# A change to a kernel

A Trainium2 kernel in raw Bass. Each change is traced through the code before it is run; then its result is given, and at the end why.

## The inputs

From the reference program:

~~~python
kernel_name = 'mk_cond_seq_d2_seqx_r8_58cd03'
~~~

The reference program's inputs, by name, type and shape:

~~~text
x: float32 [2, 512, 128]
cond_1024: float32 [2, 128]
L0_cond_ln1_g: float32 [128]
L0_cond_ln1_b: float32 [128]
L0_cond_ln2_g: float32 [128]
L0_cond_ln2_b: float32 [128]
L0_cond_ada_w: float32 [128, 768]
L0_cond_ada_b: float32 [768]
L0_cond_grid_wq: float32 [128, 128]
L0_cond_grid_wk: float32 [128, 128]
L0_cond_grid_wv: float32 [128, 128]
L0_cond_grid_wo: float32 [128, 128]
L0_cond_reg_wq: float32 [128, 128]
L0_cond_reg_wk: float32 [128, 128]
L0_cond_reg_wv: float32 [128, 128]
L0_cond_reg_wo: float32 [128, 128]
L0_cond_ent_wq: float32 [128, 128]
L0_cond_ent_wk: float32 [128, 128]
L0_cond_ent_wv: float32 [128, 128]
L0_cond_ent_wo: float32 [128, 128]
L0_cond_sem_wq: float32 [128, 128]
L0_cond_sem_wk: float32 [128, 128]
L0_cond_sem_wv: float32 [128, 128]
L0_cond_sem_wo: float32 [128, 128]
L0_cond_fus_wg: float32 [512, 4]
L0_cond_fus_bg: float32 [4]
L0_cond_fus_wo: float32 [128, 128]
L0_cond_ffn_w1: float32 [128, 512]
L0_cond_ffn_w2: float32 [512, 128]
L0_cond_ffn_w3: float32 [128, 512]
L1_cond_norm_g: float32 [128]
L1_cond_norm_b: float32 [128]
L1_cond_Wq: float32 [128, 128]
L1_cond_bq: float32 [128]
L1_cond_Wk: float32 [128, 128]
L1_cond_bk: float32 [128]
L1_cond_Wv: float32 [128, 128]
L1_cond_bv: float32 [128]
L1_cond_emb_W: float32 [128, 256]
L1_cond_emb_b: float32 [256]
L1_cond_sn_g: float32 [128]
L1_cond_sn_b: float32 [128]
L1_cond_out_W: float32 [128, 128]
L1_cond_out_b: float32 [128]
~~~

## The kernel

This version passes the check below. Parts that the changes do not touch are left out, as marked.

~~~python
from contextlib import ExitStack
import concourse.bass as bass
from concourse import mybir
F32 = mybir.dt.float32
BF16 = mybir.dt.bfloat16
ALU = mybir.AluOpType
ACT = mybir.ActivationFunctionType
AX = mybir.AxisListType
P = 128
B, S, D = 2, 512, 128
T = B * S
NT = T // P
QT = S // P
H, DH = 16, 8
G = 4
NG = H // G
F = 512
FT = F // P
SCALE = 1.0 / DH ** 0.5
TERMS = 6
DATA = TERMS * DH
HALF = P // 2
BIAS = 3 * QT
MROW = DATA + BIAS
PARTS = 3
CROWS = HALF - DATA
OUTS = 16 * 2 * 3
LOADS = 16 * 2 * 2
STEPS = 2 * B * NG
VW = 32
WARM = 15
WARM_S = 20
T_AT = (5, 7, 9, 11)
O_AT = (10, 11)
BULK = 112
HEADS = (1, 0, 3, 2)
LOC_SOFT = 4
WO_EVAC = 11
MT_EVAC = 17
C_GAIN, C_BIAS, C_NG, C_NB, C_BK, C_COND, C_ADA, C_END = 0, 3, 6, 7, 8, 9, 11, 17
A_W, A_ID, A_GW, A_HM, A_LM, A_END = (C_END + n for n in (0, 768, 896, 1152, 1280, 1304))
R_G, R_BQ, R_BV, R_OB, R_COND, R_FB, R_END = 0, 256, 384, 512, 640, 896, 900
W_WO, W_FWO, W_FWG, W_W1, W_W3, W_W2, W_QV, W_K, W_OUT, W_END = (
    0, 512, 640, 656, 1168, 1680, 2192, 2448, 2576, 2704)
def program(nc, x, pk_a, pk_b, pk_c, rows, cst_bf, stk_c, out):
    ctx = ExitStack()
    with ctx:
        def sb(name, shape, dt=F32):
            return ctx.enter_context(nc.sbuf_tensor(name, shape, dt))
        def sem(name):
            return ctx.enter_context(nc.semaphore(name))
        qk_dram = [[nc.dram_tensor(f"qk_{t}{s}", [B * NG, G, DH, TERMS, S], BF16).ap() for s in "kq"] for t in "gs"]
        x_sb = sb("x_sb", [P, NT, D])
        pa = sb("pa", [P, A_END])
        wb = sb("wb", [P, 1536])
        wc = sb("wc", [P, W_END])
        rw = sb("rw", [P, R_END])
        cb = sb("cb", [P, 6 * P], BF16)
        stk = sb("stk", [P, 4, 2, G // 2, S], BF16)
        nxb = sb("nx", [P, B, S])
        nxs = sb("nxs", [P, B, S])
        vc = sb("vc", [P, 2, B * NG, QT, G * DH])
        vb = sb("vb", [P, 4, QT, G, VW])
        prod = sb("prod", [P, 5 * NT * D])
        parts_mem = sb("parts", [P, 4, 3, B, S], BF16)
        kv = sb("kv", [P, 5, 2, NT, D])
        ql = sb("ql", [P, 2, NT, D])
        o_sb = sb("o_sb", [P, 2, QT, B * NG + 1, G * DH])
        oev = sb("oev", [P, S])
        mneg = sb("mneg", [P, 2, G * QT])
        mres = sb("mres", [P, 2, G * QT])
        mprt = sb("mprt", [P, 2, QT, G, PARTS], BF16)
        mrow = sb("mrow", [G * 3, 2, S], BF16)
        orec = sb("orec", [P, QT * G])
        mv = sb("mv", [P, 4, NT, 2])
        bst = sb("bst", [P, NT, 6])
        rstd = sb("rstd", [P, 4, NT])
        mhalf = sb("mhalf", [P, NT])
        sil = sb("sil", [P, 4, B])
        silb = sb("silb", [P, B, P])
        ada = sb("ada", [P, 6, B])
        ga = sb("ga", [P, 3, B])
        ba = sb("ba", [P, 3, B])
        gr = sb("gr", [P, B, 2 * D])
        ls = sb("ls", [P, 5 * NT * H])
        lsm = sb("lsm", [P, 2, NT * H])
        wop = sb("wop", [P, B, 4, D + 4])
        a_buf = parts_mem[:, :, :, :, :].rearrange("p a b c d -> p (a b c d)")[:, 0:8192].bitcast(F32) \
            .rearrange("p (n g s) -> p n g s", n=2, g=G)
        kvf = kv[:, :, :, :, :].rearrange("p a b c d -> p (a b c d)")
        resid = [kvf[:, S * k:S * (k + 1)] for k in range(3)]
        xh1 = kvf[:, 2048:3072].rearrange("p (t d) -> p t d", t=NT)
        pv = prod[:, :].rearrange("p (n t d) -> p n t d", n=5, t=NT)
        o_loc = pv[:, 1:4:2]
        woT_sb = oev[:, :].rearrange("p (i c) -> p i c", i=4)
        ident = pa[:, A_ID:A_ID + P]
        hmask = pa[:, A_HM:A_HM + P]
        lmask = pa[:, A_LM:A_LM + 3 * NT]
        ident_b = cb[:, 0:P]
        def ident_h(half, f):
            return cb[HALF * half:HALF * (half + 1), P * (2 + f):P * (3 + f)]
        def diag_h(half, f):
            return cb[HALF * half:HALF * (half + 1), P * (4 + f):P * (5 + f)]
        oT_sb = kvf[:, 0:2048].rearrange("p (n i c) -> p n i c", n=QT, i=4)
        xh = kvf[:, 2048:3072].rearrange("p (t d) -> p t d", t=NT)
        nT = kvf[:, 3072:4096].rearrange("p (b s) -> p b s", b=B)
        th = kvf[:, 4096:5120].rearrange("p (n s) -> p n s", n=2)
        hv = kvf[:, 5120:6144].rearrange("p (n s) -> p n s", n=2)
        q_sb = kvf[:, 6144:7168].rearrange("p (t d) -> p t d", t=NT)
        v_sb = kvf[:, 7168:8192].rearrange("p (t d) -> p t d", t=NT)
        ctx_sb = kvf[:, 8192:8448].rearrange("p (b d) -> p b d", b=B)
        kx = kvf[:, 8448:9472].rearrange("p (b s) -> p b s", b=B)
        u_sb = a_buf.rearrange("p n g s -> p (n g s)").rearrange("p (f b s) -> p f b s", f=FT, b=B)
        kt_sb = prod[:, 0:1024].rearrange("p (t d) -> p t d", t=NT)
        qT_sb = prod[:, 1024:2048].rearrange("p (b s) -> p b s", b=B)
        hT = prod[:, 2048:3072].rearrange("p (b s) -> p b s", b=B)
        t4 = prod[:, 3072:4096].rearrange("p (b s) -> p b s", b=B)
        xgb = prod[:, 4096:5120].rearrange("p (t d) -> p t d", t=NT)
        small = ql[:, 0].rearrange("p t d -> p (t d)")
        gate = small[:, 0:32].rearrange("p (k j c) -> p k j c", k=NT // 2, j=2)
        gate_r = small[:, 32:48].rearrange("p (k n j) -> p k n j", k=NT // 2, n=2)
        gate_3 = small[:, 48:80].rearrange("p (k j c) -> p k j c", k=NT // 2, j=2)
        qmx = small[:, 96:224].rearrange("p (b c) -> p b c", b=B)
        qsm = small[:, 224:352].rearrange("p (b c) -> p b c", b=B)
        ksm = small[:, 352:368].rearrange("p (b c) -> p b c", b=B)
        cgb = small[:, 368:624].rearrange("p (b d) -> p b d", b=B)
        cgh = small[:, 624:880].rearrange("p (b d) -> p b d", b=B)
        OUT_BANKS = ((0, 1, 7), (2, 3, 4), (0, 1, 6), (0, 1, 7))
        OW = D + 4
        LAST = ((0, 1, 7), (2, 3, 4))
        ps = ctx.enter_context(nc.psum_tensor("ps", [P, 8, 512], F32))
        def bank(i):
            return ps[:, i, :]
        names = """warm_in warmed x0_in x1_in pa_in pg_in wqk_in wb_in wo_in wc_in rg_in rw_in cb_in cst_in grid0_out sem0_out
          grid1_out sem1_out kv_moved out_done dve_chain act_chain gp_chain tanh_c siluT silb_ready ada_mm gr_mm ga_ready gr_ready var1 rstd1 xh1_ready xT1
          nx_ready nxs_ready qk_mm part1 resid1 part2 part3 tok_mm tok_act ones_set
          primed s_ready s_max split_step m_split mt_ready mt_evac st_ready st_free a_free o_evac ot_ready o_norm o_rec
          loc_scores loc_max loc_soft loc_exp loc_sum loc_inv loc_out
          woT woT_sb fold_mm fold_sb oT oT_sb p_mm logits gate_exp x1_step
          var2 rstd2 xh2_ready xT2 nx2 h_mm h_tanh h_v u_ready y_mm x2_done
          var3 rstd3 xh3_ready xT3 nx3 qv_mm k_mm q_max qv_ready q_exp k_max k_exp kt_mm kt_sb ctx_mm ctx_sb qT qT_sb
          yl_mm var4 rstd4 xh4_ready xT4 h4 h4_tanh u4 z_mm o_ready gb_ready""".split()
        sm = {n: sem(n) for n in names}
        load_done = [sem(f"load_done{u}") for u in range(4)]
        v_done = [sem(f"v_done{u}") for u in range(4)]
        m_done = [[sem(f"m_done{u}_{p}") for p in range(2)] for u in range(4)]
        def chainer(eng, s):
            count = [0]
            def link(ins):
                count[0] += 1
                ins.then_inc(s, 1)
                eng.wait_ge(s, count[0])
            return link
        block = ctx.enter_context(nc.Block())
        qk_out = [[sm["grid0_out"], sm["grid1_out"]], [sm["sem0_out"], sm["sem1_out"]]]
        @block.sync
        def _(sp):
            xs = x.rearrange("b (t p) d -> b p t d", p=P)
            sp.dma_start(x_sb[:, 0:QT, :], xs[0]).then_inc(sm["x0_in"], 16)
            sp.dma_start(pa[:, 0:A_GW], pk_a[:, 0:A_GW]).then_inc(sm["pa_in"], 16)
            sp.dma_start(wb[:, 0:512], pk_b[:, 0:512]).then_inc(sm["wqk_in"], 16)
            sp.dma_start(x_sb[:, QT:NT, :], xs[1]).then_inc(sm["x1_in"], 16)
            sp.dma_start(wb[:, 512:1536], pk_b[:, 512:1536]).then_inc(sm["wb_in"], 16)
            sp.dma_start(cb[:, :], cst_bf).then_inc(sm["cb_in"], 16)
            sp.dma_start(pa[:, A_GW:A_END], pk_a[:, A_GW:A_END]).then_inc(sm["pg_in"], 16)
            sp.dma_start(rw[:, R_G:R_BQ], rows[:, R_G:R_BQ]).then_inc(sm["rg_in"], 16)
            stk_r = stk[:, :, :, :, :].rearrange("r a b c d -> r (a b c d)")
            for half in range(2):
                sp.dma_start(stk_r[HALF * half + DATA:HALF * (half + 1), :], stk_c).then_inc(sm["cst_in"], 16)
            def parts_out(i):
                b, n = i // 4, i % 4
                ty, side = n // 2, n % 2
                dst = qk_dram[ty][side].rearrange("(b g) h d j q -> b (g h d) j q", b=B)[b]
                runs = ((5, 1, 0), (3, 2, 0), (0, 3, 0)) if side else ((0, 3, 0), (3, 2, 1), (5, 1, 2))
                for k, (j0, c, first) in enumerate(runs):
                    sp.wait_ge(sm[f"part{k + 1}"], i + 1)
                    src = parts_mem[:, n, first:first + (c if side else 1), b, :]
                    sp.dma_start(dst[:, j0:j0 + c, :], src if side else src.broadcast_to([P, c, S])) \
                        .then_inc(qk_out[ty][b], 16)
            def load(u, bg):
                for side in range(2):
                    src = qk_dram[u % 2][side].rearrange("n (p s) d j q -> n s (d j) p q", s=2)
                    for half in range(2):
                        sp.dma_start(stk[HALF * half:HALF * half + DATA, u, side, :, :], src[bg, half]) \
                            .then_inc(load_done[u], 16)
            def max_rows(step):
                u = step % 4
                sp.wait_ge(sm["mt_evac"], step + 1)
                for h in HEADS:
                    at = HALF * (h % 2) + MROW
                    sp.dma_start(stk[at:at + PARTS, u, 1, h // 2, :],
                                 mrow[PARTS * h:PARTS * (h + 1), u % 2, :]).then_inc(m_done[u][h // 2], 16)
            def neighbours():
                sp.wait_ge(sm["tok_act"], 3 * NT)
                for slot, to, at, edge, tile_to, tile_at in ((0, 1, 0, 0, 1, 0), (2, 0, 1, P - 1, 0, 1)):
                    far = P - 1 - edge
                    end = (NT - 1) * (edge > 0)
                    for dst, src in ((kv[to:to + BULK, slot], kv[at:at + BULK, 1]),
                                     (kv[to + BULK:to + P - 1, slot], kv[at + BULK:at + P - 1, 1]),
                                     (kv[edge:edge + 1, slot, :, tile_to:tile_to + NT - 1],
                                      kv[far:far + 1, 1, :, tile_at:tile_at + NT - 1]),
                                     (kv[edge:edge + 1, slot, :, end], kv[edge:edge + 1, 1, :, end])):
                        sp.dma_start(dst, src).then_inc(sm["kv_moved"], 16)
# ... lines 204 to 236 left out
            def inv_std(k, eps, t0, t1, var, ready):
                gp.wait_ge(*var)
                link(gp.tensor_scalar(rstd[:, k, t0:t1], mv[:, k, t0:t1, 1], eps, None, ALU.add))
                gp.tensor_tensor(rstd[:, k, t0:t1], rstd[:, k, t0:t1], mhalf[:, t0:t1], ALU.pow).then_inc(ready, 1)
# ... lines 241 to 253 left out
            def spread_v(n):
                u, bg = n % 4, n // 2
                gp.tensor_copy(vb[:, u, :, :, 0:DH].rearrange("p k h c -> p k h c"),
                               vc[:, u % 2, bg].rearrange("p k (h c) -> p k h c", h=G)).then_inc(v_done[u], 1)
# ... lines 258 to 279 left out
            def local_products(n0, n1):
                for n in range(n0, n1):
                    ins = gp.tensor_tensor(pv[:, n], kv[:, n, 0], ql[:, 0 if n < 3 else 1], ALU.mult)
                link(ins)
            def local_halve(n0, n1, w):
                g = slice(n0 * NT * H, n1 * NT * H)
                link(gp.tensor_tensor(pg[:, g, 0:w], pg[:, g, 0:w], pg[:, g, w:2 * w], ALU.add))
            def local_weights(n):
                w = ls[:, n * NT * H:(n + 1) * NT * H].unsqueeze(2).broadcast_to([P, NT * H, DH])
                link(gp.tensor_tensor(pv[:, n].rearrange("p t (h d) -> p (t h) d", d=DH),
                                      kv[:, n, 1].rearrange("p t (h d) -> p (t h) d", d=DH), w, ALU.mult))
# ... lines 291 to 350 left out
        def max_evac(act, step, par):
            act.wait_ge(sm["mt_ready"], step + 1)
            act.activation(mrow[:, par, :], bank(7)[0:3 * G, 0:S // 2].bitcast(BF16), ACT.Copy).then_inc(sm["mt_evac"], 1)
        @block.scalar
        def _(act):
# ... lines 356 to 359 left out
            def nx1(b):
                act.wait_ge(sm["xT1"], b + 1)
                act.activation(nxb[:, b, :], bank(b), ACT.Identity, scale=ga[:, 0, b:b + 1],
                               bias=ba[:, 0, b:b + 1]).then_inc(sm["nx_ready"], 1)
# ... lines 364 to 387 left out
            for j in range(NT, 3 * NT):
# ... lines 389 to 393 left out
                else:
                    act.activation(kv[:, 4, :, j - 2 * NT, :], src[:, 0:256].rearrange("p (a d) -> p a d", a=2), ACT.Copy) \
                        .then_inc(sm["tok_act"], 1)
                if j == WO_EVAC:
                    act.wait_ge(sm["woT"], 1)
                    act.activation(woT_sb, bank(7).rearrange("p (i c) -> p i c", i=4), ACT.Copy).then_inc(sm["woT_sb"], 1)
                if j == MT_EVAC:
                    max_evac(act, 0, 0)
            def o_evac(n):
                act.wait_ge(sm["a_free"], 4 * n + 2)
                act.wait_ge(sm["ot_ready"], n + 1)
                act.activation(oev[:, :], bank(6), ACT.Copy).then_inc(sm["o_evac"], 1)
            def step(n):
                for kt in range(QT):
                    act.wait_ge(sm["a_free"], 4 * n + kt + 1)
                    for p in range(2):
                        act.wait_ge(sm["st_ready"], 8 * n + 2 * kt + p + 1)
                        act.activation(a_buf[:, kt % 2, 2 * p:2 * p + 2, :], ps[:, 2 + 2 * p:4 + 2 * p, :], ACT.Exp) \
                            .then_inc(sm["st_free"], 1)
                        if kt == 0 and p == 1:
                            o_evac(n)
                        if kt == 1 and p == 0 and n + 1 < STEPS:
                            max_evac(act, n + 1, (n + 1) % 2)
                    if n == LOC_SOFT + 2 and kt == 0:
                        act.wait_ge(sm["loc_soft"], 1)
                        act.activation(ls[:, :], ls[:, :], ACT.Exp).then_inc(sm["loc_exp"], 1)
                    if n == STEPS - 1 and kt == 3:
                        gate_exp(0)
            def gate_exp(k):
                act.wait_ge(sm["logits"], k + 1)
                act.activation(gate[:, k], gate[:, k], ACT.Exp).then_inc(sm["gate_exp"], 1)
# ... lines 425 to 430 left out
            def nx2(b):
                act.wait_ge(sm["xT2"], b + 1)
                act.activation(nT[:, b, :], bank((5, 0)[b]), ACT.Identity, scale=ga[:, 1, b:b + 1],
                               bias=ba[:, 1, b:b + 1]).then_inc(sm["nx2"], 1)
            def h_tanh(b, f):
                n = FT * b + f
                act.wait_ge(sm["h_mm"], 2 * n + 1)
                if n >= 2:
                    act.wait_ge(sm["h_v"], n - 1)
                act.activation(th[:, n % 2], bank(2 + 2 * (n % 2)), ACT.Tanh, scale=0.5).then_inc(sm["h_tanh"], 1)
            def nx3(b):
                act.wait_ge(sm["xT3"], b + 1)
                act.activation(nT[:, b, :], bank(LAST[b][0]), ACT.Identity, scale=pa[:, C_NG:C_NG + 1],
                               bias=pa[:, C_NB:C_NB + 1]).then_inc(sm["nx3"], 1)
            def k_exp(b):
                act.wait_ge(sm["k_max"], b + 1)
                act.activation(kx[:, b, :], bank(LAST[b][2]), ACT.Exp, bias=ksm[:, b, 2:3],
                               accum_out=ksm[:, b, 3:4]).then_inc(sm["k_exp"], 1)
            def q_exp(b):
                act.wait_ge(sm["q_max"], b + 1)
                qb = q_sb[:, QT * b:QT * (b + 1), :]
                act.activation(qb, qb, ACT.Exp).then_inc(sm["q_exp"], 1)
            def k_copy(b):
                act.wait_ge(sm["kt_mm"], b + 1)
                act.activation(kt_sb[:, QT * b:QT * (b + 1), :], bank(LAST[b][2]).rearrange("p (t d) -> p t d", t=QT),
                               ACT.Copy).then_inc(sm["kt_sb"], 1)
            def q_copy(b):
                act.wait_ge(sm["qT"], b + 1)
                act.activation(qT_sb[:, b, :], bank(LAST[b][0]), ACT.Copy).then_inc(sm["qT_sb"], 1)
            def h4(b):
                act.wait_ge(sm["xT4"], b + 1)
                act.activation(hT[:, b, :], bank(LAST[b][0]), ACT.Identity, scale=ga[:, 2, b:b + 1],
                               bias=ba[:, 2, b:b + 1]).then_inc(sm["h4"], 1)
                act.wait_ge(sm["h4"], b + 1)
                act.activation(t4[:, b, :], hT[:, b, :], ACT.Tanh, scale=0.5).then_inc(sm["h4_tanh"], 1)
            def o_copy(t):
                act.wait_ge(sm["oT"], t + 1)
                act.activation(oT_sb[:, t % QT], bank(5 + t % 2 * 2).rearrange("p (i c) -> p i c", i=4), ACT.Copy) \
                    .then_inc(sm["oT_sb"], 1)
            gate_exp(1)
            o_copy(4)
            o_copy(5)
            o_copy(6)
            o_copy(7)
            nx2(0)
            gate_exp(2)
            h_tanh(0, 0)
            h_tanh(0, 1)
            gate_exp(3)
            h_tanh(0, 2)
            h_tanh(0, 3)
            nx2(1)
            h_tanh(1, 0)
            h_tanh(1, 1)
            nx3(0)
            h_tanh(1, 2)
            h_tanh(1, 3)
            k_exp(0)
            k_copy(0)
            q_exp(0)
            q_copy(0)
            nx3(1)
            k_exp(1)
            k_copy(1)
            h4(0)
            q_exp(1)
            q_copy(1)
            h4(1)
        @block.vector
        def _(dve):
            link = chainer(dve, sm["dve_chain"])
            def normalise(k, t, dst, src):
                return dve.tensor_scalar(dst, src, mv[:, k, t, 0:1], rstd[:, k, t:t + 1], ALU.subtract, ALU.mult)
            dve.memset(parts_mem[:, 0, 0, 0, :], 0.0).then_inc(sm["warm_in"], 1)
            def stats1(b):
                dve.wait_ge(sm[f"x{b}_in"], 16)
                for t in range(QT * b, QT * (b + 1)):
                    ins = dve.bn_stats(bst[:, t, :], x_sb[:, t, :])
                link(ins)
                for t in range(QT * b, QT * (b + 1)):
                    ins = dve.bn_aggr(mv[:, 0, t, :], bst[:, t, :])
                ins.then_inc(sm["var1"], 1)
            stats1(0)
            dve.wait_ge(sm["tanh_c"], 1)
            link(dve.scalar_tensor_tensor(sil[:, 1, :], sil[:, 0, :], 1.0, pa[:, C_COND:C_COND + B], ALU.add, ALU.mult))
            dve.tensor_scalar(sil[:, 2, :], sil[:, 1, :], 0.5, None, ALU.mult).then_inc(sm["siluT"], 1)
            dve.wait_ge(sm["var1"], 1)
            dve.wait_ge(sm["rstd1"], 1)
            for t in range(QT):
                normalise(0, t, xh1[:, t, :], x_sb[:, t, :]).then_inc(sm["xh1_ready"], 1)
            dve.wait_ge(sm["ada_mm"], 1)
            link(dve.tensor_tensor(ada[:, :, :], bank(2)[:, 0:12].rearrange("p (j b) -> p j b", b=B),
                                   pa[:, C_ADA:C_ADA + 6].unsqueeze(2).broadcast_to([P, 6, B]), ALU.add))
            sc = ada[:, 0:3, :]
            dve.scalar_tensor_tensor(ga[:, :, :], sc, 1.0,
                                     pa[:, C_GAIN:C_GAIN + 3].unsqueeze(2).broadcast_to([P, 3, B]), ALU.add, ALU.mult)
            link(dve.scalar_tensor_tensor(ba[:, :, :], sc, 1.0,
                                          pa[:, C_BIAS:C_BIAS + 3].unsqueeze(2).broadcast_to([P, 3, B]), ALU.add, ALU.mult))
            dve.tensor_tensor(ba[:, :, :], ba[:, :, :], ada[:, 3:6, :], ALU.add).then_inc(sm["ga_ready"], 1)
            stats1(1)
            for i in range(9):
                if i < 8:
                    b, n = i // 4, i % 4
                    dve.wait_ge(sm["part1"], i + 1)
                    if i >= 3:
                        dve.wait_ge(sm["part3"], i - 2)
                    dve.scalar_tensor_tensor(resid[i % 3], bank(4 + n), SCALE if n % 2 else 1.0, parts_mem[:, n, 0, b, :],
                                             ALU.mult, ALU.subtract).then_inc(sm["resid1"], 1)
                if i >= 1:
                    b, n = (i - 1) // 4, (i - 1) % 4
                    dve.wait_ge(sm["resid1"], i)
                    dve.wait_ge(sm["part2"], i)
                    dve.tensor_tensor(parts_mem[:, n, 2, b, :], resid[(i - 1) % 3], parts_mem[:, n, 1, b, :], ALU.subtract) \
                        .then_inc(sm["part3"], 1)
            def row_max(step, r):
                if r == 0 and step >= 2:
                    dve.wait_ge(sm["m_split"], step - 1)
                dve.wait_ge(sm["s_ready"], 16 * step + r + 1)
                dve.tensor_reduce(mneg[:, step % 2, r:r + 1], bank(r % 2), AX.X, ALU.max, negate=True) \
                    .then_inc(sm["s_max"], 1)
            def o_inv(n):
                t7 = bank(7).rearrange("p (n c) -> p n c", c=VW)
                dve.wait_ge(sm["ot_ready"], n + 2)
                dve.reciprocal(orec[:, :].unsqueeze(2), t7[:, :, DH:DH + 1]).then_inc(sm["o_rec"], 1)
            def o_norm(n, ty, slot):
                t4d = bank(7).rearrange("p (q h c) -> p q h c", q=QT, c=VW)
                dve.wait_ge(sm["o_rec"], n + 1)
                dst = o_sb[:, ty, :, slot, :].rearrange("p q (h d) -> p q h d", d=DH)
                inv = orec[:, :].rearrange("p (q h) -> p q h", q=QT).unsqueeze(3).broadcast_to([P, QT, G, DH])
                dve.tensor_tensor(dst, t4d[:, :, :, 0:DH], inv, ALU.mult).then_inc(sm["o_norm"], 1)
            def fold(k):
                i, n, bk = ((0, 3, 6), (3, 1, 7))[k // 3]
                src = bank(bk)[:, 0:n * (D + 4)].rearrange("p (i c) -> p i c", i=n)
                b = k % 3
                if k == 0:
                    dve.wait_ge(sm["fold_mm"], 1)
                if b < B:
                    dve.tensor_tensor(wop[:, b, i:i + n, 0:D], src[:, :, 0:D],
                                      gr[:, b:b + 1, 0:D].broadcast_to([P, n, D]), ALU.mult)
                else:
                    ins = dve.tensor_copy(wop[:, :, i:i + n, D:D + 4],
                                          src[:, :, D:D + 4].unsqueeze(1).broadcast_to([P, B, n, 4]))
                if k == 5:
                    ins.then_inc(sm["fold_sb"], 1)
                    dve.wait_ge(sm["fold_sb"], 1)
                    dve.memset(bank(6), 1.0).then_inc(sm["primed"], 1)
            def gate_rows():
                dve.wait_ge(sm["gr_mm"], 1)
                dve.wait_ge(sm["rg_in"], 16)
                link(dve.tensor_tensor(gr[:, :, :], bank(6).rearrange("p (b c) -> p b c", b=B),
                                       rw[:, R_G:R_G + 256].unsqueeze(1).broadcast_to([P, B, 256]), ALU.add))
                dve.tensor_scalar(gr[:, :, D:2 * D], gr[:, :, D:2 * D], 0.5, None, ALU.mult).then_inc(sm["gr_ready"], 1)
            for step in range(2):
                for r in range(4 * G):
                    row_max(step, r)
                    if step == 0 and r == 1:
                        gate_rows()
                    if step == 1 and 4 <= r < 10:
                        fold(r - 4)
            def step_max(n):
                ahead = n + 2 < STEPS
                for r in range(4 * G):
                    if ahead:
                        row_max(n + 2, r)
                    if r == 8:
                        o_inv(n)
                    if r == 9:
                        o_norm(n, (n + 1) % 2, (n + 1) // 2)
                    if n == LOC_SOFT and r == 3:
                        dve.wait_ge(sm["loc_scores"], 1)
                        link(dve.tensor_tensor(lsm[:, :, :], l5[:, 0:4:3, :], l5[:, 1:5:3, :], ALU.max))
                        dve.tensor_tensor(lsm[:, 0, :], lsm[:, 0, :], l5[:, 2, :], ALU.max).then_inc(sm["loc_max"], 1)
                    if n == LOC_SOFT + 5 and r == 3:
                        dve.wait_ge(sm["loc_sum"], 1)
                        dve.reciprocal(lsm[:, :, :], lsm[:, :, :]).then_inc(sm["loc_inv"], 1)
                    if n == STEPS - 2 and r in T_AT:
                        t = T_AT.index(r)
                        dve.wait_ge(sm["oT"], t + 1)
                        dve.tensor_copy(oT_sb[:, t], bank(t % 2).rearrange("p (i c) -> p i c", i=4)) \
                            .then_inc(sm["oT_sb"], 1)
            def gate_logits(k):
                g, g3 = gate[:, k], gate_3[:, k]
                b0, _, b3 = OUT_BANKS[k]
                dve.wait_ge(sm["p_mm"], 2 * (k + 1))
                first3 = ps[:, b0:b0 + 2, 0:3 * OW].rearrange("p j (i c) -> p j c i", i=3)
                fourth = bank(b3)[:, 0:2 * OW].rearrange("p (j c) -> p j c", j=2)
                dve.tensor_reduce(g, first3[:, :, D:OW, :], AX.X, ALU.add)
                link(dve.tensor_tensor(g3, fourth[:, :, D:OW], rw[:, R_FB:R_FB + 4].unsqueeze(1).broadcast_to([P, 2, 4]),
                                       ALU.add))
                link(dve.tensor_tensor(g, g, g3, ALU.add))
                link(dve.tensor_reduce(gate_r[:, k, 0], g, AX.X, ALU.max))
                dve.tensor_tensor(g, g, gate_r[:, k, 0].unsqueeze(2).broadcast_to([P, 2, 4]), ALU.subtract) \
                    .then_inc(sm["logits"], 1)
            def x1_pair(k):
                g = gate[:, k]
                dve.wait_ge(sm["gate_exp"], k + 1)
                link(dve.tensor_reduce(gate_r[:, k, 1], g, AX.X, ALU.add))
                link(dve.reciprocal(gate_r[:, k, 1], gate_r[:, k, 1]))
                link(dve.tensor_tensor(g, g, gate_r[:, k, 1].unsqueeze(2).broadcast_to([P, 2, 4]), ALU.mult))
                for m in range(8):
                    j, i = m % 2, m // 2
                    t = 2 * k + j
                    if m >= 2:
                        dve.wait_ge(sm["x1_step"], 8 * k + m - 1)
                    src = bank(OUT_BANKS[k][j])[:, OW * i:OW * i + D] if i < 3 else \
                        bank(OUT_BANKS[k][2])[:, OW * j:OW * j + D]
                    dve.scalar_tensor_tensor(x_sb[:, t, :], src, g[:, j, i:i + 1], x_sb[:, t, :], ALU.mult, ALU.add) \
                        .then_inc(sm["x1_step"], 1)
            def norm_stats(k, b, src, ready, done=0):
                for t in range(done, QT):
                    ins = dve.bn_stats(bst[:, QT * b + t, :], src[:, t, :])
                link(ins)
                for t in range(QT):
                    ins = dve.bn_aggr(mv[:, k, QT * b + t, :], bst[:, QT * b + t, :])
                ins.then_inc(ready, 1)
            def xhat(k, b, src, var, inv, ready):
                dve.wait_ge(inv, b + 1)
                dve.wait_ge(var, b + 1)
                for t in range(QT):
                    normalise(k, QT * b + t, xh[:, QT * b + t, :], src[:, t, :]).then_inc(ready, 1)
            def tiles(b):
                return x_sb[:, QT * b:QT * (b + 1), :]
            def early_stats2(b):
                dve.wait_ge(sm["x1_step"], 16 * b + 8)
                for t in range(2):
                    dve.bn_stats(bst[:, QT * b + t, :], tiles(b)[:, t, :])
            def stats2(b):
                dve.wait_ge(sm["x1_step"], 16 * (b + 1))
                norm_stats(1, b, tiles(b), sm["var2"], done=2)
            def xh2(b):
                xhat(1, b, tiles(b), sm["var2"], sm["rstd2"], sm["xh2_ready"])
            l5 = ls[:, :].rearrange("p (n c) -> p n c", n=5)
            for n in range(STEPS):
                step_max(n)
            def ffn(b, f):
                n = FT * b + f
                dve.wait_ge(sm["h_tanh"], n + 1)
                dve.scalar_tensor_tensor(hv[:, n % 2], th[:, n % 2], 1.0, bank(2 + 2 * (n % 2)), ALU.add, ALU.mult) \
                    .then_inc(sm["h_v"], 1)
                dve.wait_ge(sm["h_v"], n + 1)
                dve.wait_ge(sm["h_mm"], 2 * n + 2)
                dve.tensor_tensor(u_sb[:, f, b, :], hv[:, n % 2], bank(3 + 2 * (n % 2)), ALU.mult).then_inc(sm["u_ready"], 1)
            def x2(b):
                dve.wait_ge(sm["y_mm"], b + 1)
                hb = xh[:, QT * b:QT * (b + 1), :]
                link(dve.tensor_tensor(hb, bank(6).rearrange("p (t d) -> p t d", t=QT),
                                       gr[:, b:b + 1, D:2 * D].broadcast_to([P, QT, D]), ALU.mult))
                dve.tensor_tensor(tiles(b), tiles(b), hb, ALU.add).then_inc(sm["x2_done"], 1)
                dve.wait_ge(sm["x2_done"], b + 1)
                norm_stats(2, b, tiles(b), sm["var3"])
            def xh3(b):
                xhat(2, b, tiles(b), sm["var3"], sm["rstd3"], sm["xh3_ready"])
            def k_max(b):
                k = ksm[:, b, :]
                dve.wait_ge(sm["k_mm"], b + 1)
                link(dve.tensor_reduce(k[:, 0:1], bank(LAST[b][2]), AX.X, ALU.max))
                link(dve.tensor_tensor(k[:, 1:2], k[:, 0:1], pa[:, C_BK:C_BK + 1], ALU.add))
                dve.tensor_tensor(k[:, 2:3], pa[:, C_BK:C_BK + 1], k[:, 1:2], ALU.subtract).then_inc(sm["k_max"], 1)
            def heads(b):
                return q_sb[:, QT * b:QT * (b + 1), :].rearrange("p t (h d) -> p (t h) d", d=DH)
            def q_max(b):
                dve.wait_ge(sm["qv_mm"], b + 1)
                x0 = LAST[b][0]
                qv = ps[:, x0:x0 + 2, :].rearrange("p n (t c) -> p (n t) c", t=2)
                link(dve.tensor_tensor(q_sb[:, QT * b:QT * (b + 1), :], qv[:, :, 0:D],
                                       rw[:, R_BQ:R_BQ + P].unsqueeze(1).broadcast_to([P, QT, D]), ALU.add))
                link(dve.tensor_reduce(qmx[:, b, :], heads(b), AX.X, ALU.max))
                dve.tensor_tensor(heads(b), heads(b), qmx[:, b, :].unsqueeze(2).broadcast_to([P, QT * H, DH]), ALU.subtract) \
                    .then_inc(sm["q_max"], 1)
                dve.tensor_tensor(v_sb[:, QT * b:QT * (b + 1), :], qv[:, :, D:2 * D],
                                  rw[:, R_BV:R_BV + P].unsqueeze(1).broadcast_to([P, QT, D]), ALU.add) \
                    .then_inc(sm["qv_ready"], 1)
            def q_sums(b):
                dve.wait_ge(sm["q_exp"], b + 1)
                link(dve.tensor_reduce(qsm[:, b, :], heads(b), AX.X, ALU.add))
                link(dve.reciprocal(qsm[:, b, :], qsm[:, b, :]))
            def context(b):
                dve.wait_ge(sm["k_exp"], b + 1)
                link(dve.reciprocal(ksm[:, b, 4:5], ksm[:, b, 3:4]))
                dve.wait_ge(sm["ctx_mm"], b + 1)
                dve.scalar_tensor_tensor(ctx_sb[:, b, :], bank(LAST[b][1])[:, 0:D], ksm[:, b, 4:5], hmask,
                                         ALU.mult, ALU.mult).then_inc(sm["ctx_sb"], 1)
            def stats4(b):
                dve.wait_ge(sm["yl_mm"], b + 1)
                yb = xh[:, QT * b:QT * (b + 1), :]
                link(dve.tensor_tensor(yb.rearrange("p t (h d) -> p (t h) d", d=DH),
                                       bank(LAST[b][2]).rearrange("p (g d) -> p g d", d=DH),
                                       qsm[:, b, :].unsqueeze(2).broadcast_to([P, QT * H, DH]), ALU.mult))
                norm_stats(3, b, yb, sm["var4"])
            def xh4(b):
                xhat(3, b, xh[:, QT * b:QT * (b + 1), :], sm["var4"], sm["rstd4"], sm["xh4_ready"])
            def silu4(b):
                dve.wait_ge(sm["h4_tanh"], b + 1)
                dve.scalar_tensor_tensor(t4[:, b, :], t4[:, b, :], 1.0, hT[:, b, :], ALU.add, ALU.mult) \
                    .then_inc(sm["u4"], 1)
            def result(b):
                dve.wait_ge(sm["gb_ready"], b + 1)
                for half in range(2):
                    t = slice(QT * b + 2 * half, QT * b + 2 * half + 2)
                    dve.wait_ge(sm["z_mm"], 2 * b + half + 1)
                    z = bank(LAST[b][1 - half])[:, 0:2 * D].rearrange("p (t d) -> p t d", t=2)
                    ins = dve.tensor_tensor(xh[:, t, :], z, cgh[:, b:b + 1, :].broadcast_to([P, 2, D]), ALU.mult)
                link(ins)
                for half in range(2):
                    t = slice(QT * b + 2 * half, QT * b + 2 * half + 2)
                    dve.tensor_tensor(x_sb[:, t, :], xh[:, t, :], xgb[:, t, :], ALU.add).then_inc(sm["o_ready"], 1)
# ... lines 737 to 781 left out
        def _(pe):
# ... lines 783 to 794 left out
            def transposes(bk, src, dst, ready, base):
                for t in range(QT):
                    pe.wait_ge(ready, base + t + 1)
                    ins = pe.transpose(bank(bk)[:, P * t:P * (t + 1)], src[:, base + t, :], ident)
                ins.then_inc(dst, 1)
            transposes(0, xh1, sm["xT1"], sm["xh1_ready"], 0)
            def gate_row_product():
                pe.wait_ge(sm["pg_in"], 16)
                pe.wait_ge(sm["silb_ready"], 1)
                pe.wait_ge(sm["resid1"], 7)
                for b in range(B):
                    ins = pe.matmul(bank(6)[:, 256 * b:256 * (b + 1)], silb[:, b, :], pa[:, A_GW:A_GW + 256],
                                    start=True, stop=True)
                ins.then_inc(sm["gr_mm"], 1)
            def qk_product(i):
                b, n = i // 4, i % 4
                pe.wait_ge(sm["nx_ready"], b + 1)
                if i >= 4:
                    pe.wait_ge(sm["resid1"], i - 3)
                pe.matmul(bank(4 + n), wb[:, P * n:P * (n + 1)], nxb[:, b, :], start=True, stop=True).then_inc(sm["qk_mm"], 1)
            def token_product(j, halves=(0, 1)):
                dst = bank(2 + j % 4)
                if halves[0] == 0:
                    if j == 0:
                        pe.wait_ge(sm["ga_ready"], 1)
                    elif 2 <= j < 4:
                        pe.wait_ge(sm["resid1"], 3 + j)
                    elif j >= 4:
                        done = j - 3
                        pe.wait_ge(sm["tok_act"], 2 * min(done, NT) + max(done - NT, 0))
                b, q = j % NT // QT, j % QT
                side, c = (nxb, 512 * (1 + j // NT)) if j < 2 * NT else (nxs, 1280)
                for half in halves:
                    ins = pe.matmul(dst[:, 256 * half:256 * (half + 1)], side[:, b, P * q:P * (q + 1)],
                                    wb[:, c + 256 * half:c + 256 * (half + 1)], start=True, stop=True)
                if halves[-1] == 1 or j >= 2 * NT:
                    ins.then_inc(sm["tok_mm"], 1)
            def token_unit(k):
                if k < 24:
                    token_product(4 + k // 2, (k % 2,))
                else:
                    token_product(k - 8, (0,))
            pe.wait_ge(sm["wqk_in"], 16)
            for i in range(4):
                qk_product(i)
            transposes(1, xh1, sm["xT1"], sm["xh1_ready"], QT)
            pe.wait_ge(sm["wb_in"], 16)
            for j in range(2):
                token_product(j)
            for i in range(4, 8):
                qk_product(i)
            for j in range(2, 4):
                token_product(j)
            gate_row_product()
            def keep_warm(bk, n):
                for _ in range(n):
                    pe.matmul(bank(bk)[:, 0:2 * P], ident_b, cb[:, 0:2 * P], start=True, stop=True)
            def wo_transposes():
                pe.wait_ge(sm["wo_in"], 16)
                for i in range(4):
                    ins = pe.transpose(bank(7)[:, P * i:P * (i + 1)], wc[:, W_WO + P * i:W_WO + P * (i + 1)], ident)
                ins.then_inc(sm["woT"], 1)
            def fold():
                pe.wait_ge(sm["woT_sb"], 1)
                pe.wait_ge(sm["gr_ready"], 1)
                for i in range(4):
                    dst = bank(6 + i // 3)[:, (D + 4) * (i % 3):(D + 4) * (i % 3 + 1)]
                    pe.matmul(dst[:, 0:D], woT_sb[:, i, :], wc[:, W_FWO:W_FWO + D], start=True, stop=True)
                    ins = pe.matmul(dst[:, D:D + 4], woT_sb[:, i, :], wc[:, W_FWG + 4 * i:W_FWG + 4 * (i + 1)],
                                    start=True, stop=True)
                ins.then_inc(sm["fold_mm"], 1)
            def score(step, r):
                u, half, q, pair = step % 4, r % 2, r // G, r % G // 2
                at = HALF * half
                dst = bank(r % 2)
                if 16 * step + r >= 2:
                    pe.wait_ge(sm["s_max"], 16 * step + r - 1)
                ins = pe.matmul(dst, stk[at:at + MROW, u, 1, pair, P * q:P * (q + 1)], stk[at:at + MROW, u, 0, pair, :],
                                start=True, stop=u % 2 == 1)
                if u % 2 == 1:
                    ins.then_inc(sm["s_ready"], 1)
            def score_diag(step, r, f):
                half, q = r % 2, r // G
                if step % 2 == 0:
                    ins = pe.matmul(bank(r % 2)[:, P * q:P * (q + 1)], ident_h(half, f), diag_h(half, f),
                                    start=False, stop=f == 1)
                    if f == 1:
                        ins.then_inc(sm["s_ready"], 1)
            def score_t(step, kt, h):
                u, half, pair = step % 4, h % 2, h // 2
                at = HALF * half
                if half == 1:
                    pe.wait_ge(sm["st_free"], 8 * step + 2 * kt + pair + 1)
                ins = pe.matmul(bank(2 + h), stk[at:at + MROW + PARTS, u, 0, pair, P * kt:P * (kt + 1)],
                                stk[at:at + MROW + PARTS, u, 1, pair, :], start=True, stop=u % 2 == 1)
                if u % 2 == 1 and half == 0:
                    ins.then_inc(sm["st_ready"], 1)
            def score_t_diag(step, kt, h, f):
                half = h % 2
                if step % 2 == 0:
                    ins = pe.matmul(bank(2 + h)[:, P * kt:P * (kt + 1)], ident_h(half, f), diag_h(half, f),
                                    start=False, stop=f == 1)
                    if half == 0 and f == 1:
                        ins.then_inc(sm["st_ready"], 1)
            def weighted(step, kt, half):
                u = step % 4
                if half == 0:
                    pe.wait_ge(sm["st_free"], 2 + 8 * step + 2 * kt + 2)
                    if kt == 0:
                        pe.wait_ge(v_done[u], step // 4 + 1)
                        pe.wait_ge(sm["o_evac"], step + 1)
                q = slice(S // 2 * half, S // 2 * (half + 1))
                for h in range(G):
                    ins = pe.matmul(bank(6)[VW * h:VW * (h + 1), q], vb[:, u, kt, h, :],
                                    a_buf[:, kt % 2, h, q], start=kt == 0 and half == 0, stop=kt == QT - 1 and half == 1)
                if half == 1:
                    ins.then_inc(sm["a_free"], 1)
            def o_back(n):
                if n + 1 < STEPS:
                    pe.wait_ge(sm["mt_evac"], n + 2)
                else:
                    pe.wait_ge(sm["o_norm"], n)
                pe.wait_ge(sm["o_evac"], n + 1)
                for q in range(QT):
                    ins = pe.transpose(bank(7)[:, P * q:P * (q + 1)], oev[:, P * q:P * (q + 1)], ident)
                ins.then_inc(sm["ot_ready"], 1)
            def max_t(step):
                pe.wait_ge(sm["m_split"], step + 1)
                if step >= 2:
                    pe.wait_ge(sm["o_norm"], step - 1)
                elif step == 1:
                    pe.wait_ge(sm["mt_evac"], 1)
                for q in range(QT):
                    ins = pe.transpose(bank(7)[0:PARTS * G, HALF * q:HALF * (q + 1)].bitcast(BF16),
                                       mprt[:, step % 2, q].rearrange("p h c -> p (h c)"), ident_b)
                ins.then_inc(sm["mt_ready"], 1)
            pe.wait_ge(sm["cb_in"], 16)
            keep_warm(0, WARM_S)
            pe.wait_ge(sm["cst_in"], 32)
            pe.wait_ge(sm["nxs_ready"], 2)
            for step in range(2):
                pe.wait_ge(load_done[step], LOADS)
                for r in range(4 * G):
                    score(step, r)
                    for f in range(2):
                        score_diag(step, r, f)
                    token_unit(16 * step + r)
                    if step == 0 and r == 12:
                        wo_transposes()
                    if step == 1 and r == 1:
                        fold()
                    if step == 1 and r == 10:
                        pe.wait_ge(sm["fold_sb"], 1)
                        max_t(0)
            pe.wait_ge(sm["tok_act"], 4 * NT)
            for h in HEADS:
                if h % 2 == 1:
                    pe.wait_ge(m_done[0][h // 2], 32)
                score_t(0, 0, h)
                for f in range(2):
                    score_t_diag(0, 0, h, f)
            def out_t(t):
                b, q = t // QT, t % QT
                if t == 0:
                    pe.wait_ge(sm["loc_out"], 1)
                    pe.wait_ge(sm["s_max"], 16 * STEPS)
                elif t == QT:
                    pe.wait_ge(sm["o_norm"], STEPS + 1)
                elif t not in (1, QT + 1):
                    pe.wait_ge(sm["oT_sb"], t - 1)
                def tile(ty):
                    first = b * NG + 1
                    return o_sb[:, ty, q, first:first + NG, :].rearrange("p g c -> p (g c)")
                srcs = [tile(0), o_loc[:, 0, t, :], o_loc[:, 1, t, :], tile(1)]
                for i, src in enumerate(srcs):
                    ins = pe.transpose(bank((t % 2, 5 + t % 2 * 2)[b])[:, P * i:P * (i + 1)], src, ident)
                ins.then_inc(sm["oT"], 1)
            def out_product(t):
                k, j = t // 2, t % 2
                pe.wait_ge(sm["oT_sb"], (QT, QT, NT, NT)[k])
                if k == 0:
                    pe.wait_ge(sm["o_norm"], STEPS)
                elif k >= 2:
                    pe.wait_ge(sm["x1_step"], 8 if k == 2 else 24)
                    pe.wait_ge(sm["o_evac"], STEPS + 1)
                for i in range(4):
                    bk, c = (OUT_BANKS[k][j], OW * i) if i < 3 else (OUT_BANKS[k][2], OW * j)
                    ins = pe.matmul(bank(bk)[:, c:c + OW], oT_sb[:, t % QT, i, :], wop[:, t // QT, i, :],
                                    start=True, stop=True)
                ins.then_inc(sm["p_mm"], 1)
            def score_pair(n, kt, j):
                s, t = (n + 2, 4 * kt + j), (n, kt + 1, HEADS[j])
                if kt == QT - 1:
                    t = (n + 1, 0, HEADS[j])
                    if n + 1 < STEPS and j % 2 == 0:
                        pe.wait_ge(m_done[(n + 1) % 4][j // 2], 32 * ((n + 1) // 4 + 1))
                ahead, more = n + 2 < STEPS, t[0] < STEPS
                if ahead:
                    score(*s)
                if more:
                    score_t(*t)
                for f in range(2):
                    if ahead:
                        score_diag(*s, f)
                    if more:
                        score_t_diag(*t, f)
                r = 4 * kt + j
                if n == STEPS - 2 and r in T_AT:
                    out_t(T_AT.index(r))
                elif n == STEPS - 1 and r in O_AT:
                    out_product(O_AT.index(r))
            def step(n):
                for kt in range(QT):
                    if kt == 0 and n + 2 < STEPS:
                        pe.wait_ge(load_done[(n + 2) % 4], LOADS * ((n + 2) // 4 + 1))
                    score_pair(n, kt, 0)
                    score_pair(n, kt, 1)
                    weighted(n, kt, 0)
                    score_pair(n, kt, 2)
                    score_pair(n, kt, 3)
                    weighted(n, kt, 1)
                    if kt == 0 and n + 1 < STEPS:
                        max_t(n + 1)
                    if kt == 1:
                        o_back(n)
            for n in range(STEPS):
                step(n)
            def h_products(b, f):
                n = FT * b + f
                pe.wait_ge(sm["nx2"], b + 1)
                if n >= 2:
                    pe.wait_ge(sm["u_ready"], n - 1)
                for k, w in enumerate((W_W1, W_W3)):
                    pe.matmul(bank(2 + 2 * (n % 2) + k), wc[:, w + P * f:w + P * (f + 1)], nT[:, b, :],
                              start=True, stop=True).then_inc(sm["h_mm"], 1)
            def ffn_out(b, f):
                pe.wait_ge(sm["u_ready"], FT * b + f + 1)
                if b > 0 and f == 0:
                    pe.wait_ge(sm["x2_done"], b)
                for t in range(QT):
                    ins = pe.matmul(bank(6)[:, P * t:P * (t + 1)], u_sb[:, f, b, P * t:P * (t + 1)],
                                    wc[:, W_W2 + P * f:W_W2 + P * (f + 1)], start=f == 0 and t == 0,
                                    stop=f == FT - 1 and t == QT - 1)
                if f == FT - 1:
                    ins.then_inc(sm["y_mm"], 1)
            def kqv(b):
                x0, x1, x2 = LAST[b]
                pe.wait_ge(sm["nx3"], b + 1)
                pe.wait_ge(sm["nx2"], B)
                pe.matmul(bank(x2), wc[:, W_K:W_K + D], nT[:, b, :], start=True, stop=True).then_inc(sm["k_mm"], 1)
                for t in range(QT):
                    ins = pe.matmul(ps[:, x0 + t // 2, 256 * (t % 2):256 * (t % 2 + 1)], nT[:, b, P * t:P * (t + 1)],
                                    wc[:, W_QV:W_QV + 256], start=True, stop=True)
                ins.then_inc(sm["qv_mm"], 1)
            def k_back(b):
                pe.wait_ge(sm["k_exp"], b + 1)
                for t in range(QT):
                    ins = pe.transpose(bank(LAST[b][2])[:, P * t:P * (t + 1)], kx[:, b, P * t:P * (t + 1)], ident)
                ins.then_inc(sm["kt_mm"], 1)
            def q_back(b):
                pe.wait_ge(sm["q_exp"], b + 1)
                pe.wait_ge(sm["qv_ready"], b + 1)
                for t in range(QT):
                    ins = pe.transpose(bank(LAST[b][0])[:, P * t:P * (t + 1)], q_sb[:, QT * b + t, :], ident)
                ins.then_inc(sm["qT"], 1)
            def context(b):
                pe.wait_ge(sm["kt_sb"], b + 1)
                pe.wait_ge(sm["qv_ready"], b + 1)
                for t in range(QT):
                    ins = pe.matmul(bank(LAST[b][1])[:, 0:D], kt_sb[:, QT * b + t, :], v_sb[:, QT * b + t, :],
                                    start=t == 0, stop=t == QT - 1)
                ins.then_inc(sm["ctx_mm"], 1)
            def linear_out(b):
                pe.wait_ge(sm["ctx_sb"], b + 1)
                pe.wait_ge(sm["qT_sb"], b + 1)
                for t in range(QT):
                    ins = pe.matmul(bank(LAST[b][2])[:, P * t:P * (t + 1)], qT_sb[:, b, P * t:P * (t + 1)], ctx_sb[:, b, :],
                                    start=True, stop=True)
                ins.then_inc(sm["yl_mm"], 1)
            def last_product(b):
                pe.wait_ge(sm["u4"], b + 1)
                for half in range(2):
                    for j in range(2):
                        t = 2 * half + j
                        ins = pe.matmul(bank(LAST[b][1 - half])[:, P * j:P * (j + 1)], t4[:, b, P * t:P * (t + 1)],
                                        wc[:, W_OUT:W_OUT + D], start=True, stop=True)
                    ins.then_inc(sm["z_mm"], 1)
            def xT2(b):
                pe.wait_ge(sm["oT_sb"], NT)
                transposes((5, 0)[b], xh, sm["xT2"], sm["xh2_ready"], QT * b)
            def xT3(b):
                transposes(LAST[b][0], xh, sm["xT3"], sm["xh3_ready"], QT * b)
            def xT4(b):
                transposes(LAST[b][0], xh, sm["xT4"], sm["xh4_ready"], QT * b)
# ... lines 1089 to 1181 left out
def kernel(**inputs):
# ... lines 1183 to 1189 left out
    def block(w, j):
        return w[..., P * j:P * (j + 1)]
# ... lines 1192 to 1210 left out
    args = [nc.dram_tensor(k, v.shape, mybir.dt.from_np(v.dtype), kind="ExternalInput").ap() for k, v in arrays.items()]
    args.append(nc.dram_tensor("out", (B, S, D), F32, kind="ExternalOutput").ap())
# ... lines 1213 to 1216 left out
~~~

## The check

Each version is built for the chip and then run in the instruction-level simulator with its race detector on. The run must end, and the outputs must be finite and agree with the reference within bounds. A version can fail by a data race, a semaphore race, a deadlock, NaN or inf, wrong values, a read of memory that it has not written, or a refusal by the build. The simulator fills memory that was never written with NaN and refuses most reads of bytes that still belong to an earlier tile.

## Change 1, to the kernel above

~~~diff
--- before.py
+++ after.py
@@ -35,8 +35,8 @@
 BULK = 112
 HEADS = (1, 0, 3, 2)
 LOC_SOFT = 4
-WO_EVAC = 11
-MT_EVAC = 17
+WO_EVAC = 10
+MT_EVAC = 16
 C_GAIN, C_BIAS, C_NG, C_NB, C_BK, C_COND, C_ADA, C_END = 0, 3, 6, 7, 8, 9, 11, 17
 A_W, A_ID, A_GW, A_HM, A_LM, A_END = (C_END + n for n in (0, 768, 896, 1152, 1280, 1304))
 R_G, R_BQ, R_BV, R_OB, R_COND, R_FB, R_END = 0, 256, 384, 512, 640, 896, 900
@@ -943,7 +943,7 @@
                         wo_transposes()
                     if step == 1 and r == 1:
                         fold()
-                    if step == 1 and r == 10:
+                    if step == 1 and r == 8:
                         pe.wait_ge(sm["fold_sb"], 1)
                         max_t(0)
             pe.wait_ge(sm["tok_act"], 4 * NT)
~~~

### Trace

1. Hunk by hunk. Hunk 1: `WO_EVAC` 11 to 10, `MT_EVAC` 17 to 16. These set the ScalarE token trip `j` after which bank 7 is copied to `woT_sb` (semaphores `woT`, `woT_sb`) and to `mrow[:, 0]` (`mt_ready`, `mt_evac`). Hunk 2: in the TensorE loop for step 1, the wait on `fold_sb` plus `max_t(0)` moves from after r = 10 to after r = 8. It touches `mprt`, bank 7 and `m_split`.

2. `WO_EVAC` = 10. Does ScalarE wait on `woT` before TensorE can raise it? TensorE runs `wo_transposes()` at step 0, r = 12, after `token_unit(12)` = `token_product(10, (0,))`. Product 10 is finished by `token_unit(13)`, at r = 13. Products up to r = 12 need `tok_act` for done = 10 - 3 = 7, that is 14, supplied by trips 0 to 6. Trip 10 is therefore not needed before the transposes are issued, and `wo_transposes` itself waits only on `wo_in`. The copy still waits on `woT` >= 1, so the data is ordered. This closes at `act.wait_ge(sm["woT"], 1)`.

3. `MT_EVAC` = 16. Trip 16 uses product 16, from `token_unit(24)` = `token_product(16, (0,))`, issued at step 1, r = 8. After that trip ScalarE waits on `mt_ready` >= 1. With `max_t(0)` directly after `token_unit(24)` in r = 8, TensorE needs nothing from trip 17 first. `token_product(16)` asks for done = 13: 2 * 8 + 5 = 21 `tok_act` increments, earlier trips only. On this pair alone no cycle appears, provided `max_t(0)` can be reached and completed.

4. Can `max_t(0)` be reached? Its gate is `pe.wait_ge(sm["fold_sb"], 1)`. The printed increment is in VectorE's `fold(k)`: `if k == 5: ins.then_inc(sm["fold_sb"], 1)`. The VectorE loop runs `row_max(step, r)` first, then `if step == 1 and 4 <= r < 10: fold(r - 4)`. So r = 4 gives fold(0), r = 8 gives fold(4), and r = 9 gives fold(5). Only r = 9 raises `fold_sb`, and only after `row_max(1, 9)` in program order.

5. What does `row_max(1, 9)` need? `dve.wait_ge(sm["s_ready"], 16 * step + r + 1)` is 16 + 9 + 1 = 26. Step 0 gives 16 increments, one per row, from `score_diag` with f = 1. In step 1, u = 1, so `score` gives one per row and `score_diag` does nothing. After `score(1, 8)` the total is 16 + 9 = 25. The 26th comes from `score(1, 9)`.

6. TensorE order in the changed loop: at r = 8 it issues `score(1, 8)`, the empty diagonals, `token_unit(24)`, then stops on `fold_sb` >= 1. `score(1, 9)` comes after that wait on the same queue. The Trainium skill's TensorE page says matmuls stay in program order and only weight loads are pulled ahead, so the reorder window cannot issue that score past the wait.

7. The cycle: TensorE waits for `fold_sb`, which follows `row_max(1, 9)`, which waits for `s_ready` = 26, which needs `score(1, 9)` behind TensorE's wait. Could another source raise either semaphore? The printed bodies that increment `s_ready` are `score` and `score_diag`, both on TensorE; step 2 rows come later still. `fold_sb` has the single increment in `fold(5)`. Could it be satisfied early by previous rows? Fold(4) at r = 8 covers b = 1 of the second group and has no increment, so no.

8. The old placement for comparison: at r = 10 TensorE has issued score(1, 9) and score(1, 10), with `s_ready` reaching 27. VectorE passes 26, runs fold(5), and the wait opens. `score(1, 10)` needs `s_max` >= 25, which is `row_max(1, 8)`, before fold(5); no cycle there.

9. Remaining places. Bank 7 between fold(3..5) reads and the `max_t(0)` transposes stays guarded by `fold_sb`. `m_split` is in left-out lines; whatever they do, TensorE does not pass the preceding wait. ScalarE finishes trip 16 and then stays on `mt_ready`, blocked as a consequence.

10. Weighing: the `WO_EVAC` and `MT_EVAC` moves are consistent with the token order. The moved wait closes a two-engine cycle between TensorE and VectorE that holds on every schedule, with no dependence on timing, and it is met in step 1 before any output. The forecast is a hang at step 1, r = 8.

Verdict before the run: it deadlocks (chance of passing: 2 in 100).

### Result

The version deadlocked.

~~~text
DeadlockException: Deadlock detected!
simulate(): machine quiescent with 26 timeline(s) still parked — deadlock:
  core 0 I-1288: parked on SemWait { wait: SyncWait { sync_type: semaphore, id: 145, ant_name: Some("s_ready"), wait_mode: sem_ge_imm, wait_value: Some(26), wait_reg: None }, receive_overhead_ns: 7 }
  core 0 I-131: parked on SemWait { wait: SyncWait { sync_type: semaphore, id: 150, ant_name: Some("mt_evac"), wait_mode: sem_ge_imm, wait_value: Some(1), wait_reg: None }, receive_overhead_ns: 0 }
  core 0 I-2425: parked on SemWait { wait: SyncWait { sync_type: semaphore, id: 168, ant_name: Some("fold_sb"), wait_mode: sem_ge_imm, wait_value: Some(1), wait_reg: None }, receive_overhead_ns: 12 }
  core 0 I-329: parked on SemWait { wait: SyncWait { sync_type: semaphore, id: 146, ant_name: Some("s_max"), wait_mode: sem_ge_imm, wait_value: Some(32), wait_reg: None }, receive_overhead_ns: 35 }
[cut]
~~~

## Trying a fix

Step 7 found this cycle: the message's `fold_sb` 1 is TensorE's moved wait, and `s_ready` 26 is VectorE's `row_max(1, 9)`. The moved line `r == 8` is the fault; r = 9 is the earliest row whose preceding `score(1, 9)` supplies count 26. The message is cut.

~~~diff
--- before.py
+++ after.py
@@ -944,5 +944,5 @@
                     if step == 1 and r == 1:
                         fold()
-                    if step == 1 and r == 8:
+                    if step == 1 and r == 9:
                         pe.wait_ge(sm["fold_sb"], 1)
                         max_t(0)
~~~

At r = 9 `score(1, 9)` precedes the wait, so `row_max(1, 9)` and `fold(5)` can raise `fold_sb`. Before it, `token_unit(25)` starts product 17, which needs 22 `tok_act` increments, all from trips before ScalarE stops at trip 16. Both constants and an earlier `max_t(0)` than r = 10 remain. The risk is `m_split` in left-out lines, which likely follows the sixteen step-0 maxima; a hidden second fault seems unlikely. Chance of passing: 93 in 100.

The patched version passed the check.

The run confirms that moving the wait to r = 9 removes the cycle and that both moved constants hold together with it; the patched version was not run on a chip. The patch cures the fault and gives up one of the two rows by which `max_t(0)` was brought forward. Row 9 is the earliest only while VectorE keeps `4 <= r < 10`; starting its folds a row earlier would be another place to mend (not run). That `m_split` follows the step-0 maxima is a guess at left-out lines, and that earlier trips supply the 22 `tok_act` increments rests partly on left-out lines too.

## Why change 1 failed

A wait may stand in an in-order queue only behind every instruction of that queue that its own signal depends on. The old row gave that protection: the score that VectorE needed before its last fold had already been issued. The rule comes from the code's in-order queues and waits. The Trainium skill's TensorE page adds that matmuls keep program order, so a chip would hang as well (not run).

The trace in hindsight. The forecast was right, and steps 4 to 7 decided it. Recounted, these hold: done 7 gives 14, done 13 gives 21, and `score(1, 10)` needs `s_max` 25, which `row_max(1, 8)` supplies. Step 2's "supplied by trips 0 to 6" and step 9's account of ScalarE rest partly on left-out trip lines. Step 9 left `m_split` open; the parked `fold_sb` wait shows that TensorE stops before it. The patched version keeps the moved `WO_EVAC` and `MT_EVAC` and passes, so they are harmless in this check with `max_t(0)` at r = 9.

To carry over. When a wait moves earlier in one engine's loop, find the iteration in which the other engine raises that semaphore. Then count whether every signal which that iteration needs from the waiting engine, directly or through other engines, is issued before the moved wait.
